# A change to a kernel

A Trainium2 kernel in raw Bass for eight cores. Each change is traced through the code before it is run; then its result is given, and at the end why.

## The inputs

From the reference program:

~~~python
kernel_name = 'mk_xattn_seq_d2_seqx_r8_94ce6d'
~~~

The reference program's inputs, by name, type and shape, before any split over the cores:

~~~text
x: float32 [4, 256, 256]
ctx_2048: float32 [4, 256, 256]
mask_BxS2_bf1: bool [4, 256]
L0_xattn_Wq: float32 [256, 256]
L0_xattn_Wk: float32 [256, 256]
L0_xattn_Wv: float32 [256, 256]
L0_xattn_Wo: float32 [256, 256]
L0_xattn_ln_gamma: float32 [256]
L0_xattn_ln_beta: float32 [256]
L0_xattn_gate: float32 [1]
L1_xattn_ln1_scale: float32 [256]
L1_xattn_ln1_offset: float32 [256]
L1_xattn_wq1: float32 [256, 2048]
L1_xattn_bq1: float32 [2048]
L1_xattn_wk1: float32 [256, 2048]
L1_xattn_bk1: float32 [2048]
L1_xattn_wv1: float32 [256, 2048]
L1_xattn_bv1: float32 [2048]
L1_xattn_wo1: float32 [2048, 256]
L1_xattn_bo1: float32 [256]
L1_xattn_bias_k1: float32 [1, 1, 16, 128]
L1_xattn_bias_v1: float32 [1, 1, 16, 128]
L1_xattn_ln2_scale: float32 [256]
L1_xattn_ln2_offset: float32 [256]
L1_xattn_wq2: float32 [256, 2048]
L1_xattn_bq2: float32 [2048]
L1_xattn_wk2: float32 [256, 2048]
L1_xattn_bk2: float32 [2048]
L1_xattn_wv2: float32 [256, 2048]
L1_xattn_bv2: float32 [2048]
L1_xattn_wo2: float32 [2048, 256]
L1_xattn_bo2: float32 [256]
L1_xattn_bias_k2: float32 [1, 1, 16, 128]
L1_xattn_bias_v2: float32 [1, 1, 16, 128]
L1_xattn_ln_mlp_scale: float32 [256]
L1_xattn_ln_mlp_offset: float32 [256]
L1_xattn_w_fc1: float32 [256, 1024]
L1_xattn_b_fc1: float32 [1024]
L1_xattn_w_fc2: float32 [1024, 256]
L1_xattn_b_fc2: float32 [256]
~~~

## The kernel

This version passes the check below. Parts that the changes do not touch are left out, as marked.

~~~python
from contextlib import ExitStack
import numpy as np
import concourse.bass as bass
from concourse import mybir
from concourse.alu_op_type import AluOpType as ALU
ACT = mybir.ActivationFunctionType
F32 = mybir.dt.float32
F32R = mybir.dt.float32r
U8 = mybir.dt.uint8
AX_X = mybir.AxisListType.X
P = 128
CORES = 8
BATCH, SEQ, HID = 4, 256, 256
QH = BATCH * SEQ // CORES // P
assert QH == 1
KT = HID // P
TT = SEQ // P
HEADS = 16
EPS = 1e-5
HD0 = HID // HEADS
SLOT0 = 32
HT0 = P // HD0
G0_PAIR = SLOT0 // HD0
# ... lines 24 to 26 left out
LAYERS = 2
HD = 128
SCALE = float(HD) ** -0.5
QUAD = 4
QW = QUAD * HD
QUADS = LAYERS * HEADS // QUAD
LQ = HEADS // QUAD
PAIRS = LAYERS * HEADS // 2
LP = HEADS // 2
TOK = SEQ + 1
KW = SEQ + 2
FF = 1024
FT = FF // P
WARM_UP = 10
VSLOTS = 4
PT_SLOTS = 4
WSLOTS = 2
W2_AT, W2_PARTS = 10, 4
C_LN = 0
NORMS = 4
C_GATE = C_LN + NORMS * 2 * KT
C_B1 = C_GATE + 1
C_OWN = C_B1 + FT
C_BQ = C_OWN + G0_PAIR
C_BK = C_BQ + LAYERS * HEADS
C_BIASK = C_BK + LAYERS * HEADS
C_BIASV = C_BIASK + LAYERS * HEADS
C_END = C_BIASV + LAYERS * HEADS
G0 = HEADS // 2
V, K, Q, A = "V", "K", "Q", "A"
GATED_FILL = {1: [(V, 0, 0)], 2: [(V, 0, 1)], 3: [(K, 0)], 4: [(K, 1)], 5: [(V, 1, 0)], 6: [(V, 1, 1)], 7: [(K, 2)],
              8: [(K, 3)], 9: [(V, 2, 0)]}
END_FILL = [
# ... lines 60 to 63 left out
STEP_FILL = {
# ... lines 65 to 67 left out
BETA_AT = {2: -8, 3: -5, 4: 0, 5: 1, 6: 7, 7: 9}
GATED_AT = -(G0 + 3)
ACT_HI = {-12: [(V, 0, 0), (V, 0, 1)], -10: [(K, 0, 0), (K, 0, 1)], -9: [(V, 1, 0)], -8: [(V, 1, 1)],
# ... lines 71 to 75 left out
POOL_LO = {-12: [(V, 0, 1)], -10: [(K, 0, 0), (K, 0, 1)], -9: [(V, 1, 0)],
# ... lines 77 to 95 left out
RING = projection_order()
RING_AT = {item: i for i, item in enumerate(RING)}
RING_BANKS = 3
def build_program(nc, x_rows, x_t, ctx_rows, ctx_t, mask_rows, cols, ident_in, w0q, w0k, w0v, w0o,
                  wv, wk, wq, wo, bv_rows, out_rows, w1, w2, out):
    with ExitStack() as ctx:
        def sb(name, shape, dt=F32, on=ctx):
            return on.enter_context(nc.sbuf_tensor(name, shape, dt))
        def sem(name):
            return ctx.enter_context(nc.semaphore(name))
        sc = ctx.enter_context(nc.psum_tensor("sc", [P, 2, 512], F32))
        pt_ps = ctx.enter_context(nc.psum_tensor("pt_ps", [P, 512], F32))
        a_ps = ctx.enter_context(nc.psum_tensor("a_ps", [P, 512], F32))
        o_ps = ctx.enter_context(nc.psum_tensor("o_ps", [P, 512], F32))
        ring = [ctx.enter_context(nc.psum_tensor(f"ring{i}", [P, 512], F32)) for i in range(RING_BANKS)]
        def ring_bank(item):
            return ring[RING_AT[item] % RING_BANKS]
        prm = sb("prm", [P, C_END])
        ident = sb("ident", [P, P])
        x = sb("x", [P, HID])
        xb = sb("xb", [P, HID])
        xn = sb("xn", [P, HID])
        zero, eps = sb("zero", [P, P]), sb("eps", [P, 1])
        hT = sb("hT", [P, KT, P])
        rows_b = sb("rows_b", [P, LAYERS + 1, HID])
        ln_st, ln_mv = sb("ln_st", [P, TT, 6]), sb("ln_mv", [P, TT, 2])
        ln_sd, ln_rstd = sb("ln_sd", [P, TT]), sb("ln_rstd", [P, TT])
        ct_raw = sb("ct_raw", [P, KT, SEQ])
        ctxH, ctxL = sb("ctxH", [P, KT, SEQ], F32R), sb("ctxL", [P, KT, SEQ], F32R)
        unread = sb("unread", [P, 2 * NORMS])
        told = sb("told", [P, 2])
        nb, sm, rs = sb("nb", [P, 2, 2]), sb("sm", [P, 2, 2]), sb("rs", [P, 2, 2])
        pr = sb("pr", [P, 2, 2, KW])
        pt = sb("pt", [P, PT_SLOTS, 512])
        wv_raw, wk_raw, wq_raw = [sb(n, [P, 2, KT * QW]) for n in ("wv_raw", "wk_raw", "wq_raw")]
        wo_raw = sb("wo_raw", [P, QUAD * HID])
        wvH, wvL = sb("wvH", [P, WSLOTS, KT, QW], F32R), sb("wvL", [P, WSLOTS, KT, QW], F32R)
# ... lines 133 to 136 left out
        beta_rows = nc.dram_tensor("beta_rows", (QUADS, QW), F32).ap()
# ... lines 138 to 141 left out
        kH, kL = sb("kH", [P, VSLOTS, QUAD, KW], F32R), sb("kL", [P, VSLOTS, QUAD, KW], F32R)
        v = sb("v", [P, VSLOTS, TT, QW])
        a_last = sb("a_last", [P, 2, P])
        aH, aL = sb("aH", [P, 2, 2, P], F32R), sb("aL", [P, 2, 2, P], F32R)
        gated = ctx.enter_context(ExitStack())
        rows_in = gated.enter_context(ExitStack())
        c_rows, c_n = sb("c_rows", [P, TT, HID], F32, rows_in), sb("c_n", [P, TT, HID], F32, rows_in)
        rows_in.close()
        s0 = sb("s0", [P, 2, 2, SEQ], F32, gated)
        xt_raw = sb("xt_raw", [P, KT, P], F32, gated)
        anT = sb("anT", [P, KT, SEQ], F32, gated)
        w0q_s, w0k_s, w0v_s = [sb(n, [P, KT, HID], F32, gated) for n in ("w0q_s", "w0k_s", "w0v_s")]
        w0o_s = sb("w0o_s", [P, NG0, HID], F32, gated)
        q0mH, q0mL = [sb(n, [P, G0_PAIR, KT * P], F32R, gated) for n in ("q0mH", "q0mL")]
        k0H, k0L = [sb(n, [P, KT, SEQ], F32R, gated) for n in ("k0H", "k0L")]
        v0p = sb("v0p", [P, TT, HEADS, SLOT0], F32, gated)
        mask8, maskb = sb("mask8", [P, SEQ], U8, gated), sb("maskb", [P, SEQ], F32, gated)
        a0 = sb("a0", [P, NG0, P], F32, gated)
        gated.close()
        w1_s = sb("w1_s", [P, KT, FF])
        w2_s, w2H, w2L = sb("w2_s", [P, FT, HID]), sb("w2H", [P, FT, HID], F32R), sb("w2L", [P, FT, HID], F32R)
        gel = wq_raw[:, 0].rearrange("p (f q) -> p f q", q=P)
        gelH, gelL = [t[:, 0].rearrange("p k (f q) -> p (k f) q", q=P) for t in (wvH, wvL)]
        res = sb("res", [P, HID])
        d_crows = sem("d_crows")
        d_xt, d_w0q, d_prm, d_ident, d_w0k, d_w0v, d_w0o = [
            sem("d_" + n) for n in ("xt", "w0q", "prm", "ident", "w0k", "w0v", "w0o")]
        d_ct, d_mask, d_x, d_rows, d_w1, d_w2, d_out = [
            sem("d_" + n) for n in ("ct", "mask", "x", "rows", "w1", "w2", "out")]
        d_wv, d_wk, d_wq, d_beta = [[sem(f"d_{n}{i}") for i in range(2)] for n in ("wv", "wk", "wq", "beta")]
        d_bv, d_rows_out = sem("d_bv"), sem("d_rows_out")
        d_wo = [sem(f"d_wo{h}") for h in range(2)]
        c_hi, c_lo = sem("c_hi"), sem("c_lo")
        wv_hi, wv_lo, wk_hi, wk_lo = [
            [sem(f"{n}{i}") for i in range(WSLOTS)] for n in ("wv_hi", "wv_lo", "wk_hi", "wk_lo")]
        wo_hi, wo_lo = sem("wo_hi"), sem("wo_lo")
        beta_done, kb_diff, kb_scaled, kb_hi, kb_lo, kb_in = [
            sem(n) for n in ("beta_done", "kb_diff", "kb_scaled", "kb_hi", "kb_lo", "kb_in")]
        ln_stat, ln_agg, ln_dev, ln_rs, ln_xn, ln_tr, ln_aff = [
            sem(n) for n in ("ln_stat", "ln_agg", "ln_dev", "ln_rs", "ln_xn", "ln_tr", "ln_aff")]
        consts = sem("consts")
        q0_mm, q0m_hi, q0m_lo, k0_mm, k0_hi, k0_lo, v0_mm, v0_zero, v0_cp = [
            sem(n) for n in ("q0_mm", "q0m_hi", "q0m_lo", "k0_mm", "k0_hi", "k0_lo",
                             "v0_mm", "v0_zero", "v0_cp")]
        mask_s, mask_ready, gate_t, a0_cp, o0_mm = [
            sem(n) for n in ("mask_s", "mask_ready", "gate_t", "a0_cp", "o0_mm")]
# ... lines 188 to 194 left out
        as_f32 = lambda ap: ap.bitcast(F32)
        def w2_part(tile, i):
            f = FT // W2_PARTS
            return tile[:, i * f:(i + 1) * f, :]
        def context_bank(kt):
            return (ring_bank("LN0"), pt_ps)[kt]
        def gated_head(k, h):
            return k // 2 * HG0 + k % 2 + 2 * h
        def three_passes(pe, dst, lhs, rhs, first, last):
            pe.matmul(dst, lhs[0], rhs[0], start=first, stop=False)
            pe.matmul(dst, lhs[0], rhs[1], start=False, stop=False)
            return pe.matmul(dst, lhs[1], rhs[0], start=False, stop=last)
# ... lines 207 to 220 left out
        def split_count(n, halves):
            return n // WSLOTS * 2 + halves
        def heads_bank(p, h):
            hh = h if p == PAIRS - 1 else p % 2 * 2 + h
            return (ring_bank((A, p)) if p == PAIRS - 1 else a_ps)[:, hh * P:(hh + 1) * P]
        def half(ap, h):
            return ap[:, h * 512:(h + 1) * 512]
        def flat(ap):
            return ap.rearrange("p a b -> p (a b)")
        block = ctx.enter_context(nc.Block())
        @block.sync
        def _(sp):
            def load_wv(n):
                if n >= 2:
                    sp.wait_ge(wv_hi[(n - 2) % WSLOTS], split_count(n - 2, 2))
                    sp.wait_ge(wv_lo[(n - 2) % WSLOTS], split_count(n - 2, 2))
                sp.dma_start(wv_raw[:, n % 2, :], wv[n]).then_inc(d_wv[n % 2], 16)
            def load_wk(n):
                if n >= 2:
                    sp.wait_ge(wk_hi[(n - 2) % WSLOTS], split_count(n - 2, 2))
                    sp.wait_ge(wk_lo[(n - 2) % WSLOTS], split_count(n - 2, 2))
                sp.dma_start(wk_raw[:, n % 2, :], wk[n]).then_inc(d_wk[n % 2], 16)
            def load_beta(n):
                if n >= 2:
                    sp.wait_ge(v_add, TT * (n - 2) + TT)
                if n == 0:
                    sp.wait_ge(d_rows_out, 16)
                src = beta_rows[n]
                sp.dma_start(beta[:, n % 2, :], bass.AP(tensor=src.tensor, offset=src.offset,
                                                        ap=[[0, P], [1, QW]])).then_inc(d_beta[n % 2], 16)
            def load_wq(n):
                if n >= 2:
                    sp.wait_ge(q_mm, 2 * (n - 2) + 2)
                sp.dma_start(wq_raw[:, n % 2, :], wq[n]).then_inc(d_wq[n % 2], 16)
            def load_wo(n, h):
                if n >= 1:
                    sp.wait_ge(wo_hi, 2 * n + h - 1)
                    sp.wait_ge(wo_lo, 2 * n + h - 1)
                sp.dma_start(half(wo_raw, h), half(wo[n], h)).then_inc(d_wo[h], 16)
            def load_x():
                sp.dma_start(x[:, :], x_rows).then_inc(d_x, 16)
            def load_rows():
                sp.dma_start(flat(rows_b[:, :, :]), bass.AP(tensor=out_rows.tensor, offset=out_rows.offset,
                                                            ap=[[0, P], [1, (LAYERS + 1) * HID]])).then_inc(d_rows, 16)
            def load_w1():
                sp.wait_ge(x_add, 1)
                sp.dma_start(flat(w1_s[:, :, :]), w1).then_inc(d_w1, 16)
            def load_w2():
                sp.wait_ge(x_add, 1)
                sp.dma_start(flat(w2_s[:, :, :]), w2).then_inc(d_w2, 16)
            sp.dma_start(flat(c_rows[:, :, :]), ctx_rows).then_inc(d_crows, 16)
            sp.dma_start(ident[:, :], ident_in).then_inc(d_ident, 16)
            sp.dma_start(flat(bv_s[:, :, :]), bv_rows).then_inc(d_bv, 16)
            sp.dma_start(prm[:, :], cols).then_inc(d_prm, 16)
            sp.dma_start(mask8[:, :], mask_rows).then_inc(d_mask, 16)
            sp.dma_start(flat(xt_raw[:, :, :]), x_t).then_inc(d_xt, 16)
            sp.dma_start(flat(w0q_s[:, :, :]), w0q).then_inc(d_w0q, 16)
            sp.dma_start(flat(w0k_s[:, :, :]), w0k).then_inc(d_w0k, 16)
            sp.dma_start(flat(w0v_s[:, :, :]), w0v).then_inc(d_w0v, 16)
            sp.dma_start(flat(ct_raw[:, :, :]), ctx_t).then_inc(d_ct, 16)
            sp.wait_ge(beta_done, 1)
            sp.dma_start(beta_rows, beta_s[:, :]).then_inc(d_rows_out, 16)
            load_wv(0)
            load_wk(0)
            load_wv(1)
            load_beta(0)
            load_wk(1)
            load_beta(1)
            sp.dma_start(flat(w0o_s[:, :, :]), w0o).then_inc(d_w0o, 16)
            done_at = {item[:2]: step for step in sorted(POOL_LO) for item in POOL_LO[step]}
            later = [(2 * (n - 1) + h, load_wo, n, h) for n in range(1, QUADS) for h in range(2)]
            for n in range(2, QUADS):
                later += [(done_at[V, n - 2], load_wv, n), (BETA_AT[n], load_beta, n),
                          (done_at[K, n - 2], load_wk, n), (2 * (n - 2) - 1, load_wq, n)]
            later += [(-8, load_wq, 0), (-6, load_wq, 1), (-5, load_wo, 0, 0), (-5, load_wo, 0, 1)]
            later += [(7.5, load_w2), (9, load_w1), (-7.5, load_x), (-4.5, load_rows)]
            for step, load, *quad in sorted(later, key=lambda entry: entry[0]):
                load(*quad)
            sp.wait_ge(f2_add, 1)
            sp.dma_start(out, res[:, :]).then_inc(d_out, 16)
            sp.wait_ge(d_out, 16)
        @block.tensor
        def _(pe):
            def take_bank(item):
                i = RING_AT[item]
                if i >= RING_BANKS:
                    pe.wait_ge(*released(RING[i - RING_BANKS]))
                return ring_bank(item)
            def norm_transposes(i):
                pe.wait_ge(ln_xn, TT + i)
                for kt in range(KT):
                    mm = pe.transpose(pt_ps[:, kt * P:(kt + 1) * P], xn[:, kt * P:(kt + 1) * P], ident[:, :])
                mm.then_inc(ln_tr, 1)
            def project_v(n, tt):
                dst = take_bank((V, n, tt))
                pe.wait_ge(wv_lo[n % WSLOTS], split_count(n, 2))
                for kt in range(KT):
                    t = slice(tt * P, (tt + 1) * P)
                    w = n % WSLOTS
                    mm = three_passes(pe, dst[:, :], (ctxH[:, kt, t], ctxL[:, kt, t]),
                                      (wvH[:, w, kt, :], wvL[:, w, kt, :]), kt == 0, kt == KT - 1)
                mm.then_inc(v_mm, 1)
            def project_k(p):
                dst = take_bank((K, p))
                n = p // 2
                pe.wait_ge(wk_lo[n % WSLOTS], split_count(n, 2))
                for h in range(2):
                    for kt in range(KT):
                        c = (p % 2 * 2 + h) * HD
                        mm = three_passes(pe, dst[:, h * SEQ:(h + 1) * SEQ],
                                          (wkH[:, n % WSLOTS, kt, c:c + HD], wkL[:, n % WSLOTS, kt, c:c + HD]),
                                          (ctxH[:, kt, :], ctxL[:, kt, :]), kt == 0, kt == KT - 1)
                mm.then_inc(k_mm, 1)
            def project_q(p):
                dst = take_bank((Q, p))
                n = p // 2
                pe.wait_ge(d_wq[n % 2], 16 * (n // 2 + 1))
                pe.wait_ge(ln_aff, KT * (p // LP + 2))
                for h in range(2):
                    for kt in range(KT):
                        c = kt * QW + (p % 2 * 2 + h) * HD
                        mm = pe.matmul(dst[:, h * P:(h + 1) * P], wq_raw[:, n % 2, c:c + HD], hT[:, kt, :],
                                       start=kt == 0, stop=kt == KT - 1)
                mm.then_inc(q_mm, 1)
            def fill(items):
                for item in items:
                    if item[0] == V:
                        project_v(*item[1:])
                    else:
                        project_k(*item[1:])
            def keep_warm(products):
                for _ in range(products):
                    pe.matmul(sc[:, 0, 0:P], zero[:, :], zero[:, :], start=True, stop=True)
            pe.wait_ge(consts, 1)
            keep_warm(WARM_UP)
            pe.wait_ge(d_ident, 16)
            for tt in range(TT):
                pe.wait_ge(ln_xn, tt + 1)
                for kt in range(KT):
                    mm = pe.transpose(context_bank(kt)[:, tt * P:(tt + 1) * P], c_n[:, tt, kt * P:(kt + 1) * P],
                                      ident[:, :])
            mm.then_inc(ln_tr, 1)
            pe.wait_ge(d_xt, 16)
            pe.wait_ge(d_w0q, 16)
            for t in range(KT):
                for kt in range(KT):
                    mm = pe.matmul(ring_bank("Q0")[:, t * P:(t + 1) * P], w0q_s[:, kt, t * P:(t + 1) * P],
                                   xt_raw[:, kt, :], start=kt == 0, stop=kt == KT - 1)
            mm.then_inc(q0_mm, 1)
            def gated_keys(t):
                if t == 0:
                    pe.wait_ge(d_w0k, 16)
                    pe.wait_ge(ln_aff, KT)
                else:
                    pe.wait_ge(k0_lo, t)
                for kt in range(KT):
                    mm = pe.matmul(ring_bank("K0")[:, t * SEQ:(t + 1) * SEQ], w0k_s[:, kt, t * P:(t + 1) * P],
                                   anT[:, kt, :], start=kt == 0, stop=kt == KT - 1)
                mm.then_inc(k0_mm, 1)
            def gated_rows():
                dst = a_ps
                pe.wait_ge(d_w0v, 16)
                for tt in range(TT):
                    for kt in range(KT):
                        mm = pe.matmul(dst[:, tt * HID:(tt + 1) * HID], anT[:, kt, tt * P:(tt + 1) * P],
                                       w0v_s[:, kt, :], start=kt == 0, stop=kt == KT - 1)
                mm.then_inc(v0_mm, 1)
            def transposes(s):
                pe.wait_ge(s_norm, s + 1)
                if s >= 1:
                    pe.wait_ge(pt_cp, s)
                for h in range(2):
                    for tt in range(TT):
                        c = (h * TT + tt) * P
                        mm = pe.transpose(pt_ps[:, c:c + P], pr[:, s % 2, h, tt * P:(tt + 1) * P], ident[:, :])
                mm.then_inc(t_mm, 1)
            def gated_scores(k):
                if k == 0:
                    pe.wait_ge(q0m_lo, G0_PAIR)
                else:
                    pe.wait_ge(s_max, k)
# ... lines 402 to 424 left out
            def gated_output(g):
                if g == 0:
                    pe.wait_ge(d_w0o, 16)
                pe.wait_ge(a0_cp, g + 1)
                mm = pe.matmul(o_ps[:, 0:HID], a0[:, g, :], w0o_s[:, g, :], start=g == 0, stop=g == NG0 - 1)
                if g == NG0 - 1:
                    mm.then_inc(o0_mm, 1)
            gated_keys(0)
            gated_rows()
            for k in range(G0 + 2):
                if k >= 2:
                    transposes(k - 2)
                if k == 1:
                    gated_keys(1)
                    gated_scores(k)
                    pe.wait_ge(c_lo, 1)
                fill(GATED_FILL.get(k, []))
                if k < G0 and k != 1:
# ... lines 443 to 463 left out
            def values(p):
                n = p // 2
                pe.wait_ge(pt_cp, G0 + p + 1)
                pe.wait_ge(v_add, TT * n + TT)
                if p == 0:
                    pe.wait_ge(a0_cp, NG0)
# ... lines 470 to 544 left out
            keep_warm(4)
            pe.wait_ge(d_w1, 16)
            for i in range(FT // 2):
                dst = take_bank(("F", i))
# ... lines 549 to 564 left out
        def _(act):
            def norm_affine(i, kt, dst, src):
                act.wait_ge(ln_tr, i + 1)
                c = C_LN + i * 2 * KT + kt
                act.activation(dst, src, ACT.Identity, bias=prm[:, c + KT:c + KT + 1],
                               scale=prm[:, c:c + 1]).then_inc(ln_aff, 1)
            def gated_keys_hi(t):
                act.wait_ge(k0_mm, t + 1)
                act.activation(k0H[:, t, :], ring_bank("K0")[:, t * SEQ:(t + 1) * SEQ], ACT.Copy).then_inc(k0_hi, 1)
            def load_table(func, i):
                act.activation(unread[:, i:i + 1], eps[:, :], func)
            def norm_deviation(i):
                tiles = TT if i == 0 else 1
                act.wait_ge(ln_agg, TT + i)
                act.activation(ln_sd[:, 0:tiles], ln_mv[:, 0:tiles, 1], ACT.Sqrt,
                               bias=eps[:, :]).then_inc(ln_dev, 1)
            def splits_hi(step):
                for kind, n, h in ACT_HI.get(step, []):
                    raw, hi, loaded, done, used = {
                        V: (wv_raw, wvH, d_wv, wv_hi, v_mm), K: (wk_raw, wkH, d_wk, wk_hi, k_mm)}[kind]
                    act.wait_ge(loaded[n % 2], 16 * (n // 2 + 1))
                    if n >= WSLOTS:
                        act.wait_ge(used, 2 * (n - WSLOTS) + 2)
                    act.activation(half(flat(hi[:, n % WSLOTS]), h), half(raw[:, n % 2, :], h),
                                   ACT.Copy).then_inc(done[n % WSLOTS], 1)
            def exponentials(s, src, scale, width):
                act.wait_ge(s_max, s + 1)
                if s >= 2:
                    act.wait_ge(t_mm, s - 1)
                    act.wait_ge(s_rs, s - 1)
                for h in range(2):
                    e = act.activation(pr[:, s % 2, h, 0:width], src[:, h, 0:width], ACT.Exp,
                                       bias=nb[:, s % 2, h:h + 1], scale=scale, accum_out=sm[:, s % 2, h:h + 1])
                e.then_inc(s_exp, 1)
            def copy_transposed(s):
                act.wait_ge(t_mm, s + 1)
                if s >= PT_SLOTS:
                    act.wait_ge(pv_mm, s - PT_SLOTS + 1)
                act.activation(pt[:, s % PT_SLOTS, :], pt_ps[:, :], ACT.Copy).then_inc(pt_cp, 1)
            def key_hi(p):
                act.wait_ge(k_mm, p + 1)
                n = p // 2
                if n >= VSLOTS:
                    act.wait_ge(s_mm, G0 + 2 * (n - VSLOTS) + 2)
                act.activation(kH[:, n % VSLOTS, p % 2 * 2:p % 2 * 2 + 2, 0:SEQ],
                               ring_bank((K, p))[:, :].rearrange("p (h t) -> p h t", h=2),
                               ACT.Copy, scale=SCALE).then_inc(k_hi, 1)
            def query_hi(p):
                act.wait_ge(q_mm, p + 1)
                if p >= 2:
                    act.wait_ge(s_mm, G0 + p - 1)
                for h in range(2):
                    c = C_BQ + 2 * p + h
                    act.activation(qH[:, p % 2, h, :], ring_bank((Q, p))[:, h * P:(h + 1) * P], ACT.Identity,
                                   bias=prm[:, c:c + 1]).then_inc(q_hi, 1)
            def values_hi(p):
                act.wait_ge(pv_mm, G0 + p + 1)
                if p >= 2:
                    act.wait_ge(o_mm, p - 1)
                for h in range(2):
                    c = C_BIASV + 2 * p + h
                    dst = aH[:, p % 2, h, :] if p < PAIRS - 1 else a_last[:, h, :]
                    act.activation(dst, heads_bank(p, h), ACT.Identity, bias=prm[:, c:c + 1]).then_inc(a_hi, 1)
            def fill_hi(items):
                for item in items:
                    if item[0] == K:
                        key_hi(item[1])
            act.wait_ge(consts, 2)
            load_table(ACT.Sqrt, 0)
            norm_deviation(0)
            load_table(ACT.Exp, 1)
            act.wait_ge(d_prm, 16)
            act.activation(prm[:, C_GATE:C_GATE + 1], prm[:, C_GATE:C_GATE + 1], ACT.Tanh).then_inc(gate_t, 1)
            act.wait_ge(kb_scaled, 1)
            act.activation(kbH[:, :], kb_s[:, :], ACT.Copy).then_inc(kb_hi, 1)
            norm_affine(0, 0, anT[:, 0, :], context_bank(0)[:, 0:SEQ])
            act.wait_ge(d_ct, 16)
            for kt in range(KT):
                act.activation(ctxH[:, kt, :], ct_raw[:, kt, :], ACT.Copy).then_inc(c_hi, 1)
            gated_keys_hi(0)
            splits_hi(GATED_AT - 1)
            for k in range(G0 + 3):
                if k >= 4 and k % 2 == 0:
                    g = (k - 4) // 2
                    act.wait_ge(pv_mm, k - 2)
                    act.activation(a0[:, g, :], a_ps[:, g * P:(g + 1) * P], ACT.Copy).then_inc(a0_cp, 1)
                if 2 <= k < G0 + 2:
                    copy_transposed(k - 2)
                if k == 1:
                    gated_keys_hi(1)
                fill_hi(GATED_FILL.get(k - 1, []))
                splits_hi(GATED_AT + k)
# ... lines 657 to 696 left out
            for f in range(FT):
                act.wait_ge(f1_mm, f // 2 + 1)
                act.activation(gel[:, f, :], ring_bank(("F", f // 2))[:, f % 2 * P:(f % 2 + 1) * P], ACT.Gelu,
                               bias=prm[:, C_B1 + f:C_B1 + f + 1]).then_inc(f1_gelu, 1)
        @block.vector
        def _(dve):
            def norm(i, srcs, dsts, done):
                for t, src in enumerate(srcs):
                    if i == 0:
                        dve.wait_ge(d_crows, 16)
                    dve.bn_stats(ln_st[:, t, :], src).then_inc(ln_stat, 1)
                dve.wait_ge(ln_stat, done + len(srcs))
                for t in range(len(srcs)):
                    dve.bn_aggr(ln_mv[:, t, :], ln_st[:, t, :]).then_inc(ln_agg, 1)
                t = len(srcs)
                dve.wait_ge(ln_dev, i + 1)
                dve.reciprocal(ln_rstd[:, 0:t], ln_sd[:, 0:t]).then_inc(ln_rs, 1)
                dve.wait_ge(ln_rs, i + 1)
                for t, (src, dst) in enumerate(zip(srcs, dsts)):
                    dve.tensor_scalar(dst, src, ln_mv[:, t, 0:1], ln_rstd[:, t:t + 1],
                                      ALU.subtract, ALU.mult).then_inc(ln_xn, 1)
            def maxima(p):
                s = G0 + p
                dve.wait_ge(s_mm, s + 1)
                dve.wait_ge(s_exp, s - 1)
                dve.tensor_reduce(nb[:, s % 2, :], sc[:, :, 0:TOK], AX_X, ALU.max, negate=True).then_inc(s_max, 1)
            def normalise(s):
                dve.wait_ge(s_exp, s + 1)
                dve.reciprocal(rs[:, s % 2, :], sm[:, s % 2, :]).then_inc(s_rs, 1)
                dve.wait_ge(s_rs, s + 1)
                for h in range(2):
                    t = dve.tensor_scalar(pr[:, s % 2, h, 0:SEQ], pr[:, s % 2, h, 0:SEQ],
                                          rs[:, s % 2, h:h + 1], None, ALU.mult, ALU.add, accum_out=told[:, h:h + 1])
                t.then_inc(s_norm, 1)
            def value_add(n, tt):
                dve.wait_ge(v_mm, TT * n + tt + 1)
                dve.wait_ge(d_beta[n % 2], 16 * (n // 2 + 1))
                if n >= VSLOTS:
                    dve.wait_ge(pv_mm, G0 + 2 * (n - VSLOTS) + 2)
                dve.tensor_tensor(v[:, n % VSLOTS, tt, :], ring_bank((V, n, tt))[:, :], beta[:, n % 2, :],
                                  ALU.add).then_inc(v_add, 1)
            def key_lo(p):
                n = p // 2
                dve.wait_ge(k_hi, p + 1)
                hh = p % 2 * 2
                dve.scalar_tensor_tensor(kL[:, n % VSLOTS, hh:hh + 2, 0:SEQ],
                                         ring_bank((K, p))[:, :].rearrange("p (h t) -> p h t", h=2), SCALE,
                                         as_f32(kH[:, n % VSLOTS, hh:hh + 2, 0:SEQ]),
                                         ALU.mult, ALU.subtract).then_inc(k_lo, 1)
            def query_lo(p):
                dve.wait_ge(q_hi, 2 * p + 2)
                for h in range(2):
                    c = C_BQ + 2 * p + h
                    dve.scalar_tensor_tensor(qL[:, p % 2, h, :], ring_bank((Q, p))[:, h * P:(h + 1) * P],
                                             prm[:, c:c + 1], as_f32(qH[:, p % 2, h, :]),
                                             ALU.add, ALU.subtract).then_inc(q_lo, 1)
            def values_lo(p):
                dve.wait_ge(a_hi, 2 * p + 2)
                for h in range(2):
                    c, hh = C_BIASV + 2 * p + h, p % 2 * 2 + h
                    dve.scalar_tensor_tensor(aL[:, p % 2, h, :], a_ps[:, hh * P:(hh + 1) * P], prm[:, c:c + 1],
                                             as_f32(aH[:, p % 2, h, :]), ALU.add, ALU.subtract).then_inc(a_lo, 1)
            def split_wo_hi(n, h):
                dve.wait_ge(d_wo[h], 16 * (n + 1))
                if n >= 2:
                    dve.wait_ge(o_mm, 2 * (n - 2) + 2)
                dve.tensor_copy(half(flat(woH[:, n % 2]), h), half(wo_raw[:, :], h)).then_inc(wo_hi, 1)
            def fill_lo(items):
                for item in items:
                    if item[0] == V:
                        value_add(*item[1:])
                    else:
                        key_lo(item[1])
            def mask_queries():
                src = ring_bank("Q0")[:, 0:KT * P]
                for i in range(G0_PAIR):
                    dve.tensor_scalar(q0mH[:, i, :], src, prm[:, C_OWN + i:C_OWN + i + 1], None,
                                      ALU.mult).then_inc(q0m_hi, 1)
                for i in range(G0_PAIR):
                    dve.wait_ge(q0m_hi, i + 1)
                    dve.scalar_tensor_tensor(q0mL[:, i, :], src, prm[:, C_OWN + i:C_OWN + i + 1],
                                             as_f32(q0mH[:, i, :]), ALU.mult, ALU.subtract).then_inc(q0m_lo, 1)
            def gated_keys_lo(t):
                dve.wait_ge(k0_hi, t + 1)
                dve.tensor_tensor(k0L[:, t, :], ring_bank("K0")[:, t * SEQ:(t + 1) * SEQ], as_f32(k0H[:, t, :]),
                                  ALU.subtract).then_inc(k0_lo, 1)
            def gated_values_copy():
                dve.wait_ge(v0_zero, 1)
                dve.wait_ge(v0_mm, 1)
                dve.tensor_copy(v0p[:, :, :, 0:HD0].rearrange("p t h d -> p (t h) d"),
                                a_ps[:, :].rearrange("p (n d) -> p n d", d=HD0)).then_inc(v0_cp, 1)
            def gated_maxima(k):
                dve.wait_ge(s_mm, k + 1)
                if k >= 2:
                    dve.wait_ge(s_exp, k - 1)
                for h in range(2):
                    t = dve.tensor_tensor_reduce(
                        out=s0[:, k % 2, h, :], in0=sc[:, h, 0:SEQ], in1=maskb[:, :],
                        scale=-1.0, scalar=3.0e38, op0=ALU.add, op1=ALU.min, accum_out=nb[:, k % 2, h:h + 1])
                t.then_inc(s_max, 1)
            dve.memset(zero[:, :], 0.0).then_inc(consts, 1)
            dve.memset(eps[:, :], EPS).then_inc(consts, 1)
            norm(0, [c_rows[:, t, :] for t in range(TT)], [c_n[:, t, :] for t in range(TT)], 0)
            dve.wait_ge(d_prm, 16)
            dve.wait_ge(ln_tr, 1)
            dve.tensor_scalar(anT[:, 1, :], context_bank(1)[:, 0:SEQ], prm[:, C_LN + 1:C_LN + 2],
                              prm[:, C_LN + KT + 1:C_LN + KT + 2], ALU.mult, ALU.add).then_inc(ln_aff, 1)
            dve.wait_ge(d_mask, 16)
            dve.tensor_copy(maskb[:, :], mask8[:, :]).then_inc(mask_s, 1)
            dve.wait_ge(mask_s, 1)
            dve.tensor_scalar(maskb[:, :], maskb[:, :], 1.0, 3.0e38, ALU.subtract, ALU.mult).then_inc(mask_s, 1)
            dve.wait_ge(mask_s, 2)
            dve.tensor_scalar(maskb[:, :], maskb[:, :], 10.0, None, ALU.mult).then_inc(mask_ready, 1)
            dve.wait_ge(mask_ready, 1)
            dve.wait_ge(q0_mm, 1)
            mask_queries()
            gated_keys_lo(0)
            gated_maxima(0)
            dve.wait_ge(wv_hi[0], 1)
            dve.tensor_tensor(half(flat(wvL[:, 0]), 0), half(wv_raw[:, 0, :], 0), as_f32(half(flat(wvH[:, 0]), 0)),
                              ALU.subtract).then_inc(wv_lo[0], 1)
            gated_values_copy()
            for k in range(G0):
                if k >= 1:
                    gated_maxima(k)
                fill_lo(GATED_FILL.get(k - 1, []))
                if k == 1:
                    gated_keys_lo(1)
                normalise(k)
            for k in range(G0 - 1, G0 + 2):
                fill_lo(GATED_FILL.get(k, []))
            fill_lo(END_FILL[0]["values"])
            dve.wait_ge(d_x, 16)
            dve.wait_ge(gate_t, 1)
            for l in range(LAYERS):
                first, last = l * LP, (l + 1) * LP - 1
                if l == 0:
                    dve.wait_ge(o0_mm, 1)
                    dve.scalar_tensor_tensor(x[:, :], o_ps[:, 0:HID], prm[:, C_GATE:C_GATE + 1], x[:, :],
                                             ALU.mult, ALU.add).then_inc(x_add, 1)
                else:
                    dve.wait_ge(o_mm, l * LP)
                    dve.wait_ge(xb_add, l)
                    dve.tensor_tensor(x[:, :], o_ps[:, 0:HID], xb[:, :], ALU.add).then_inc(x_add, 1)
                dve.wait_ge(x_add, l + 1)
                norm(l + 1, [x[:, :]], [xn[:, :]], TT + l)
# ... lines 843 to 845 left out
                for p in range(first, min(last + 2, PAIRS - 2)):
# ... lines 847 to 858 left out
                    if W2_AT <= p < W2_AT + W2_PARTS:
                        i = p - W2_AT
                        dve.wait_ge(d_w2, 16)
                        dve.tensor_copy(w2_part(w2H, i), w2_part(w2_s, i)).then_inc(w2_hi, 1)
                    if p == last + 1:
# ... lines 864 to 881 left out
            for kt in range(KT):
                dve.tensor_scalar(hT[:, kt, :], pt_ps[:, kt * P:(kt + 1) * P],
                                  prm[:, c + kt:c + kt + 1], prm[:, c + KT + kt:c + KT + kt + 1],
                                  ALU.mult, ALU.add).then_inc(ln_aff, 1)
            dve.wait_ge(d_rows, 16)
            dve.tensor_tensor(xb[:, :], o_ps[:, 0:HID], rows_b[:, LAYERS, :], ALU.add).then_inc(xb_add, 1)
            for i in range(FT // 2):
                f = slice(2 * i, 2 * i + 2)
                dve.wait_ge(f1_gelu, 2 * i + 2)
                dve.tensor_copy(gelH[:, f, :], gel[:, f, :]).then_inc(gel_hi, 1)
                dve.wait_ge(gel_hi, i + 1)
                dve.tensor_tensor(gelL[:, f, :], gel[:, f, :], as_f32(gelH[:, f, :]), ALU.subtract).then_inc(gel_lo, 1)
            dve.wait_ge(xb_add, LAYERS + 1)
            dve.wait_ge(f2_mm, 1)
            dve.tensor_tensor(res[:, :], o_ps[:, 0:HID], xb[:, :], ALU.add).then_inc(f2_add, 1)
        @block.gpsimd
        def _(pool):
            def key_bias(n):
                if n >= VSLOTS:
                    pool.wait_ge(s_mm, G0 + 2 * (n - VSLOTS) + 2)
                for dst, src in ((kH, kbH), (kL, kbL)):
                    t = pool.tensor_scalar(dst[:, n % VSLOTS, :, SEQ:KW],
                                           as_f32(src[:, n * QUAD:(n + 1) * QUAD]).unsqueeze(2).to_broadcast(
                                               [P, QUAD, KW - SEQ]), 1.0, 1.0, ALU.mult, ALU.mult)
                t.then_inc(kb_in, 1)
            def splits_lo(step):
                for kind, n, h in POOL_LO.get(step, []):
                    raw, hi, lo, ready, done = {
                        V: (wv_raw, wvH, wvL, wv_hi, wv_lo), K: (wk_raw, wkH, wkL, wk_hi, wk_lo)}[kind]
                    pool.wait_ge(ready[n % WSLOTS], split_count(n, h + 1))
                    pool.tensor_tensor(half(flat(lo[:, n % WSLOTS]), h), half(raw[:, n % 2, :], h),
                                       as_f32(half(flat(hi[:, n % WSLOTS]), h)),
                                       ALU.subtract).then_inc(done[n % WSLOTS], 1)
            def split_wo_lo(n, h):
                pool.wait_ge(wo_hi, 2 * n + h + 1)
                if n >= 2:
                    pool.wait_ge(o_mm, 2 * (n - 2) + 2)
                pool.tensor_tensor(half(flat(woL[:, n % 2]), h), half(wo_raw[:, :], h),
                                   as_f32(half(flat(woH[:, n % 2]), h)), ALU.subtract).then_inc(wo_lo, 1)
            pool.memset(v0p[:, :, :, :], 0.0).then_inc(v0_zero, 1)
            pool.wait_ge(d_bv, 16)
            pool.tensor_tensor(beta_s[:, :], bv_s[:, 0, :], bv_s[:, 1, :], ALU.subtract).then_inc(beta_done, 1)
            pool.wait_ge(d_prm, 16)
            pool.tensor_tensor(kb_d[:, :], prm[:, C_BIASK:C_BIASK + LAYERS * HEADS],
                               prm[:, C_BK:C_BK + LAYERS * HEADS], ALU.subtract).then_inc(kb_diff, 1)
            pool.wait_ge(kb_diff, 1)
            pool.tensor_scalar(kb_s[:, :], kb_d[:, :], SCALE, 1.0, ALU.mult, ALU.mult).then_inc(kb_scaled, 1)
            pool.wait_ge(kb_hi, 1)
            pool.tensor_tensor(kbL[:, :], kb_s[:, :], as_f32(kbH[:, :]), ALU.subtract).then_inc(kb_lo, 1)
            pool.wait_ge(c_hi, KT)
            pool.tensor_tensor(ctxL[:, :, :], ct_raw[:, :, :], as_f32(ctxH[:, :, :]), ALU.subtract).then_inc(c_lo, 1)
            splits_lo(GATED_AT - 1)
            for k in range(-GATED_AT):
                splits_lo(GATED_AT + k)
                if k == 2:
                    pool.wait_ge(kb_lo, 1)
                    for n in range(VSLOTS):
                        key_bias(n)
            pool.wait_ge(d_rows, 16)
            for l in range(LAYERS):
                for p in range(l * LP, (l + 1) * LP):
                    if p < PAIRS - 1:
                        split_wo_lo(p // 2, p % 2)
                    if p % LP == 0:
                        pool.wait_ge(x_add, l + 1)
                        pool.tensor_tensor(xb[:, :], x[:, :], rows_b[:, l, :], ALU.add).then_inc(xb_add, 1)
                    splits_lo(p)
                    if W2_AT <= p < W2_AT + W2_PARTS:
                        i = p - W2_AT
                        pool.wait_ge(w2_hi, i + 1)
                        pool.tensor_tensor(w2_part(w2L, i), w2_part(w2_s, i), as_f32(w2_part(w2H, i)),
                                           ALU.subtract).then_inc(w2_lo, 1)
                    if p % 2 == 1 and VSLOTS <= p // 2 + VSLOTS < QUADS:
                        key_bias(p // 2 + VSLOTS)
def _by_partition(a):
    n = a.shape[0] // P
    return a.reshape(n, P, a.shape[1]).transpose(1, 0, 2).reshape(P, -1)
# ... lines 959 to 962 left out
    cols = []
# ... lines 964 to 972 left out
    cols = np.concatenate(cols, axis=1)
    assert cols.shape == (P, C_END)
    w0o = np.zeros((HG0, SLOT0, NG0, HID), np.float32)
    w0o[:, :HD0] = f["L0_xattn_Wo"].T.reshape(NG0, HG0, HD0, HID).transpose(1, 2, 0, 3)
    def quads(name):
        w = np.stack(layer(name)).reshape(LAYERS, KT, P, LQ, QW)
        return w.transpose(0, 3, 2, 1, 4).reshape(QUADS, P, KT * QW)
# ... lines 980 to 993 left out
        rows = f["x"][b, q * P:(q + 1) * P]
        mask = f["mask_BxS2_bf1"][b:b + 1].view(np.uint8)
# ... lines 996 to 999 left out
def kernel(**inputs):
    import concourse.bacc as bacc
    from concourse.bass_utils import run_bass_kernel_spmd
    nc = bacc.Bacc("TRN2", target_bir_lowering=False, num_devices=CORES)
    maps = _layout(inputs)
    args = {name: nc.dram_tensor(name, a.shape, mybir.dt.from_np(a.dtype), kind="ExternalInput").ap()
            for name, a in maps[0].items()}
    out = nc.dram_tensor("out", (P, HID), F32, kind="ExternalOutput").ap()
    build_program(nc, **args, out=out)
    r = run_bass_kernel_spmd(nc, maps, core_ids=list(range(CORES)))
    return np.stack([r.results[c]["out"] for c in range(CORES)]).reshape(BATCH, SEQ, HID)
~~~

## The check

Each version is built for the chip and then run in the instruction-level simulator with its race detector on. The run must end, and the outputs must be finite and agree with the reference within bounds. A version can fail by a data race, a semaphore race, a deadlock, NaN or inf, wrong values, a read of memory that it has not written, or a refusal by the build. The simulator fills memory that was never written with NaN and refuses most reads of bytes that still belong to an earlier tile.

## Change 1, to the kernel above

~~~diff
--- before.py
+++ after.py
@@ -120,7 +120,6 @@
         rows_b = sb("rows_b", [P, LAYERS + 1, HID])
         ln_st, ln_mv = sb("ln_st", [P, TT, 6]), sb("ln_mv", [P, TT, 2])
         ln_sd, ln_rstd = sb("ln_sd", [P, TT]), sb("ln_rstd", [P, TT])
-        ct_raw = sb("ct_raw", [P, KT, SEQ])
         ctxH, ctxL = sb("ctxH", [P, KT, SEQ], F32R), sb("ctxL", [P, KT, SEQ], F32R)
         unread = sb("unread", [P, 2 * NORMS])
         told = sb("told", [P, 2])
@@ -148,7 +147,7 @@
         c_rows, c_n = sb("c_rows", [P, TT, HID], F32, rows_in), sb("c_n", [P, TT, HID], F32, rows_in)
         rows_in.close()
         s0 = sb("s0", [P, 2, 2, SEQ], F32, gated)
-        xt_raw = sb("xt_raw", [P, KT, P], F32, gated)
+        xt = sb("xt", [P, KT, P], F32, gated)
         anT = sb("anT", [P, KT, SEQ], F32, gated)
         w0q_s, w0k_s, w0v_s = [sb(n, [P, KT, HID], F32, gated) for n in ("w0q_s", "w0k_s", "w0v_s")]
         w0o_s = sb("w0o_s", [P, NG0, HID], F32, gated)
@@ -163,11 +162,11 @@
         gel = wq_raw[:, 0].rearrange("p (f q) -> p f q", q=P)
         gelH, gelL = [t[:, 0].rearrange("p k (f q) -> p (k f) q", q=P) for t in (wvH, wvL)]
         res = sb("res", [P, HID])
-        d_crows = sem("d_crows")
-        d_xt, d_w0q, d_prm, d_ident, d_w0k, d_w0v, d_w0o = [
-            sem("d_" + n) for n in ("xt", "w0q", "prm", "ident", "w0k", "w0v", "w0o")]
-        d_ct, d_mask, d_x, d_rows, d_w1, d_w2, d_out = [
-            sem("d_" + n) for n in ("ct", "mask", "x", "rows", "w1", "w2", "out")]
+        d_crows, d_w0q, d_prm, d_w0k, d_w0v, d_w0o = [
+            sem("d_" + n) for n in ("crows", "w0q", "prm", "w0k", "w0v", "w0o")]
+        d_mask, d_x, d_rows, d_w1, d_w2, d_out = [
+            sem("d_" + n) for n in ("mask", "x", "rows", "w1", "w2", "out")]
+        ident_in_place, c_tr, x_tr, x_cp = [sem(n) for n in ("ident_in_place", "c_tr", "x_tr", "x_cp")]
         d_wv, d_wk, d_wq, d_beta = [[sem(f"d_{n}{i}") for i in range(2)] for n in ("wv", "wk", "wq", "beta")]
         d_bv, d_rows_out = sem("d_bv"), sem("d_rows_out")
         d_wo = [sem(f"d_wo{h}") for h in range(2)]
@@ -257,8 +256,6 @@
                     sp.wait_ge(wo_hi, 2 * n + h - 1)
                     sp.wait_ge(wo_lo, 2 * n + h - 1)
                 sp.dma_start(half(wo_raw, h), half(wo[n], h)).then_inc(d_wo[h], 16)
-            def load_x():
-                sp.dma_start(x[:, :], x_rows).then_inc(d_x, 16)
             def load_rows():
                 sp.dma_start(flat(rows_b[:, :, :]), bass.AP(tensor=out_rows.tensor, offset=out_rows.offset,
                                                             ap=[[0, P], [1, (LAYERS + 1) * HID]])).then_inc(d_rows, 16)
@@ -269,18 +266,16 @@
                 sp.wait_ge(x_add, 1)
                 sp.dma_start(flat(w2_s[:, :, :]), w2).then_inc(d_w2, 16)
             sp.dma_start(flat(c_rows[:, :, :]), ctx_rows).then_inc(d_crows, 16)
-            sp.dma_start(ident[:, :], ident_in).then_inc(d_ident, 16)
+            sp.dma_start(flat(w0q_s[:, :, :]), w0q).then_inc(d_w0q, 16)
+            sp.dma_start(x[:, :], x_rows).then_inc(d_x, 16)
+            sp.dma_start(prm[:, :], cols).then_inc(d_prm, 16)
             sp.dma_start(flat(bv_s[:, :, :]), bv_rows).then_inc(d_bv, 16)
-            sp.dma_start(prm[:, :], cols).then_inc(d_prm, 16)
+            sp.dma_start(flat(w0k_s[:, :, :]), w0k).then_inc(d_w0k, 16)
             sp.dma_start(mask8[:, :], mask_rows).then_inc(d_mask, 16)
-            sp.dma_start(flat(xt_raw[:, :, :]), x_t).then_inc(d_xt, 16)
-            sp.dma_start(flat(w0q_s[:, :, :]), w0q).then_inc(d_w0q, 16)
-            sp.dma_start(flat(w0k_s[:, :, :]), w0k).then_inc(d_w0k, 16)
             sp.dma_start(flat(w0v_s[:, :, :]), w0v).then_inc(d_w0v, 16)
-            sp.dma_start(flat(ct_raw[:, :, :]), ctx_t).then_inc(d_ct, 16)
+            load_wv(0)
             sp.wait_ge(beta_done, 1)
             sp.dma_start(beta_rows, beta_s[:, :]).then_inc(d_rows_out, 16)
-            load_wv(0)
             load_wk(0)
             load_wv(1)
             load_beta(0)
@@ -293,7 +288,7 @@
                 later += [(done_at[V, n - 2], load_wv, n), (BETA_AT[n], load_beta, n),
                           (done_at[K, n - 2], load_wk, n), (2 * (n - 2) - 1, load_wq, n)]
             later += [(-8, load_wq, 0), (-6, load_wq, 1), (-5, load_wo, 0, 0), (-5, load_wo, 0, 1)]
-            later += [(7.5, load_w2), (9, load_w1), (-7.5, load_x), (-4.5, load_rows)]
+            later += [(5, load_w2), (7, load_w1), (-4.5, load_rows)]
             for step, load, *quad in sorted(later, key=lambda entry: entry[0]):
                 load(*quad)
             sp.wait_ge(f2_add, 1)
@@ -353,19 +348,29 @@
                     pe.matmul(sc[:, 0, 0:P], zero[:, :], zero[:, :], start=True, stop=True)
             pe.wait_ge(consts, 1)
             keep_warm(WARM_UP)
-            pe.wait_ge(d_ident, 16)
+            pe.wait_ge(ident_in_place, 1)
+            pe.wait_ge(d_crows, 16)
+            for kt in range(KT):
+                for tt in range(TT):
+                    c = kt * SEQ + tt * P
+                    mm = pe.transpose(o_ps[:, c:c + P], c_rows[:, tt, kt * P:(kt + 1) * P], ident[:, :])
+            mm.then_inc(c_tr, 1)
+            pe.wait_ge(d_x, 16)
+            for kt in range(KT):
+                mm = pe.transpose(sc[:, 1, kt * P:(kt + 1) * P], x[:, kt * P:(kt + 1) * P], ident[:, :])
+            mm.then_inc(x_tr, 1)
             for tt in range(TT):
                 pe.wait_ge(ln_xn, tt + 1)
                 for kt in range(KT):
                     mm = pe.transpose(context_bank(kt)[:, tt * P:(tt + 1) * P], c_n[:, tt, kt * P:(kt + 1) * P],
                                       ident[:, :])
             mm.then_inc(ln_tr, 1)
-            pe.wait_ge(d_xt, 16)
+            pe.wait_ge(x_cp, 1)
             pe.wait_ge(d_w0q, 16)
             for t in range(KT):
                 for kt in range(KT):
                     mm = pe.matmul(ring_bank("Q0")[:, t * P:(t + 1) * P], w0q_s[:, kt, t * P:(t + 1) * P],
-                                   xt_raw[:, kt, :], start=kt == 0, stop=kt == KT - 1)
+                                   xt[:, kt, :], start=kt == 0, stop=kt == KT - 1)
             mm.then_inc(q0_mm, 1)
             def gated_keys(t):
                 if t == 0:
@@ -635,13 +640,16 @@
             load_table(ACT.Exp, 1)
             act.wait_ge(d_prm, 16)
             act.activation(prm[:, C_GATE:C_GATE + 1], prm[:, C_GATE:C_GATE + 1], ACT.Tanh).then_inc(gate_t, 1)
+            act.wait_ge(c_tr, 1)
+            act.activation(flat(ctxH[:, :, :]), o_ps[:, :], ACT.Copy).then_inc(c_hi, 1)
+            norm_affine(0, 0, anT[:, 0, :], context_bank(0)[:, 0:SEQ])
+            act.wait_ge(q0_mm, 1)
+            for i in range(G0_PAIR):
+                act.activation(q0mH[:, i, :], ring_bank("Q0")[:, 0:KT * P], ACT.Copy,
+                               scale=prm[:, C_OWN + i:C_OWN + i + 1]).then_inc(q0m_hi, 1)
+            gated_keys_hi(0)
             act.wait_ge(kb_scaled, 1)
             act.activation(kbH[:, :], kb_s[:, :], ACT.Copy).then_inc(kb_hi, 1)
-            norm_affine(0, 0, anT[:, 0, :], context_bank(0)[:, 0:SEQ])
-            act.wait_ge(d_ct, 16)
-            for kt in range(KT):
-                act.activation(ctxH[:, kt, :], ct_raw[:, kt, :], ACT.Copy).then_inc(c_hi, 1)
-            gated_keys_hi(0)
             splits_hi(GATED_AT - 1)
             for k in range(G0 + 3):
                 if k >= 4 and k % 2 == 0:
@@ -769,11 +777,8 @@
                         key_lo(item[1])
             def mask_queries():
                 src = ring_bank("Q0")[:, 0:KT * P]
+                dve.wait_ge(q0m_hi, G0_PAIR)
                 for i in range(G0_PAIR):
-                    dve.tensor_scalar(q0mH[:, i, :], src, prm[:, C_OWN + i:C_OWN + i + 1], None,
-                                      ALU.mult).then_inc(q0m_hi, 1)
-                for i in range(G0_PAIR):
-                    dve.wait_ge(q0m_hi, i + 1)
                     dve.scalar_tensor_tensor(q0mL[:, i, :], src, prm[:, C_OWN + i:C_OWN + i + 1],
                                              as_f32(q0mH[:, i, :]), ALU.mult, ALU.subtract).then_inc(q0m_lo, 1)
             def gated_keys_lo(t):
@@ -797,24 +802,22 @@
             dve.memset(zero[:, :], 0.0).then_inc(consts, 1)
             dve.memset(eps[:, :], EPS).then_inc(consts, 1)
             norm(0, [c_rows[:, t, :] for t in range(TT)], [c_n[:, t, :] for t in range(TT)], 0)
+            dve.wait_ge(x_tr, 1)
+            dve.tensor_copy(flat(xt[:, :, :]), sc[:, 1, 0:KT * P]).then_inc(x_cp, 1)
             dve.wait_ge(d_prm, 16)
             dve.wait_ge(ln_tr, 1)
             dve.tensor_scalar(anT[:, 1, :], context_bank(1)[:, 0:SEQ], prm[:, C_LN + 1:C_LN + 2],
                               prm[:, C_LN + KT + 1:C_LN + KT + 2], ALU.mult, ALU.add).then_inc(ln_aff, 1)
-            dve.wait_ge(d_mask, 16)
-            dve.tensor_copy(maskb[:, :], mask8[:, :]).then_inc(mask_s, 1)
-            dve.wait_ge(mask_s, 1)
-            dve.tensor_scalar(maskb[:, :], maskb[:, :], 1.0, 3.0e38, ALU.subtract, ALU.mult).then_inc(mask_s, 1)
-            dve.wait_ge(mask_s, 2)
-            dve.tensor_scalar(maskb[:, :], maskb[:, :], 10.0, None, ALU.mult).then_inc(mask_ready, 1)
-            dve.wait_ge(mask_ready, 1)
-            dve.wait_ge(q0_mm, 1)
+            dve.wait_ge(c_hi, 1)
+            dve.tensor_tensor(flat(ctxL[:, :, :]), o_ps[:, :], as_f32(flat(ctxH[:, :, :])),
+                              ALU.subtract).then_inc(c_lo, 1)
             mask_queries()
             gated_keys_lo(0)
-            gated_maxima(0)
             dve.wait_ge(wv_hi[0], 1)
             dve.tensor_tensor(half(flat(wvL[:, 0]), 0), half(wv_raw[:, 0, :], 0), as_f32(half(flat(wvH[:, 0]), 0)),
                               ALU.subtract).then_inc(wv_lo[0], 1)
+            dve.wait_ge(mask_ready, 1)
+            gated_maxima(0)
             gated_values_copy()
             for k in range(G0):
                 if k >= 1:
@@ -826,7 +829,6 @@
             for k in range(G0 - 1, G0 + 2):
                 fill_lo(GATED_FILL.get(k, []))
             fill_lo(END_FILL[0]["values"])
-            dve.wait_ge(d_x, 16)
             dve.wait_ge(gate_t, 1)
             for l in range(LAYERS):
                 first, last = l * LP, (l + 1) * LP - 1
@@ -918,9 +920,18 @@
                     pool.wait_ge(o_mm, 2 * (n - 2) + 2)
                 pool.tensor_tensor(half(flat(woL[:, n % 2]), h), half(wo_raw[:, :], h),
                                    as_f32(half(flat(woH[:, n % 2]), h)), ALU.subtract).then_inc(wo_lo, 1)
+            pool.wait_ge(consts, 1)
+            pool.affine_select(ident[:, :], zero[:, :], [[-1, P]], ALU.not_equal, 1.0, base=0,
+                               channel_multiplier=1).then_inc(ident_in_place, 1)
             pool.memset(v0p[:, :, :, :], 0.0).then_inc(v0_zero, 1)
             pool.wait_ge(d_bv, 16)
             pool.tensor_tensor(beta_s[:, :], bv_s[:, 0, :], bv_s[:, 1, :], ALU.subtract).then_inc(beta_done, 1)
+            pool.wait_ge(d_mask, 16)
+            pool.tensor_copy(maskb[:, :], mask8[:, :]).then_inc(mask_s, 1)
+            pool.wait_ge(mask_s, 1)
+            pool.tensor_scalar(maskb[:, :], maskb[:, :], 1.0, 3.0e38, ALU.subtract, ALU.mult).then_inc(mask_s, 1)
+            pool.wait_ge(mask_s, 2)
+            pool.tensor_scalar(maskb[:, :], maskb[:, :], 10.0, None, ALU.mult).then_inc(mask_ready, 1)
             pool.wait_ge(d_prm, 16)
             pool.tensor_tensor(kb_d[:, :], prm[:, C_BIASK:C_BIASK + LAYERS * HEADS],
                                prm[:, C_BK:C_BK + LAYERS * HEADS], ALU.subtract).then_inc(kb_diff, 1)
@@ -928,8 +939,6 @@
             pool.tensor_scalar(kb_s[:, :], kb_d[:, :], SCALE, 1.0, ALU.mult, ALU.mult).then_inc(kb_scaled, 1)
             pool.wait_ge(kb_hi, 1)
             pool.tensor_tensor(kbL[:, :], kb_s[:, :], as_f32(kbH[:, :]), ALU.subtract).then_inc(kb_lo, 1)
-            pool.wait_ge(c_hi, KT)
-            pool.tensor_tensor(ctxL[:, :, :], ct_raw[:, :, :], as_f32(ctxH[:, :, :]), ALU.subtract).then_inc(c_lo, 1)
             splits_lo(GATED_AT - 1)
             for k in range(-GATED_AT):
                 splits_lo(GATED_AT + k)
~~~

### Trace

**Step 1. The diff in order.**
- Buffers: `ct_raw` (2 KiB a partition) goes. `xt_raw` becomes `xt` with the same shape and place.
- Semaphores: `d_xt`, `d_ident` and `d_ct` go; `ident_in_place`, `c_tr`, `x_tr`, `x_cp` come. `d_crows` is made in a list.
- SP: `load_x` becomes a direct early DMA. The ident, x_t and ctx_t loads go. `load_wv(0)` moves before the `beta_done` wait. w2 moves from 7.5 to 5, w1 from 9 to 7.
- PE: four transposes of `c_rows` into `o_ps`, two of `x` into `sc[:, 1]`. Q0 reads `xt`.
- ACT: `ctxH` from `o_ps`, `q0mH` from the Q0 bank; `kbH` moves later.
- DVE: `x_cp` copy and `ctxL` come. The mask work, `q0mH` and the `d_x` wait go. `gated_maxima(0)` moves after the wvL half.
- Pool: `affine_select` into `ident`, three mask operations; `ctxL` goes.

**Step 2. Identity.** `pool.wait_ge(consts, 1)` follows the first DVE memset, the one that writes `zero`. The expression is p - j. Where it is not 0 the zero input stays; where it is 0 the fill 1.0 goes in. That is the identity, `[P, P]` in SBUF on Pool. PE has `pe.wait_ge(ident_in_place, 1)` before its first transpose, and every later use of `ident` is further down PE's stream.

**Step 3. Context transposes.** The columns are c = kt*256 + tt*128: 0, 128, 256, 384, so 512 fp32, exactly one bank. Block (kt, tt) holds c_rows[j, tt, kt*128+p] at partition p, column j. With `_by_partition`, row tt*128+j of the context sits there, so `o_ps` read as [P, KT, SEQ] is the transposed context. The body of `_layout` is partly left out; that `ctx_t` was the plain transpose of the same rows rests on the names. No group accumulates across these blocks, so clearing the bank's written bits costs nothing.

**Step 4. Who touches `o_ps`?** ACT waits `c_tr` 1, reads, and increments `c_hi` to 1. DVE waits `c_hi` 1, reads, and increments `c_lo`. ACT and DVE reading one bank at once would be a collision, by the Trainium skill's PSUM page; the `c_hi` wait separates them. The next writer is `gated_output(0)`, which needs `a0_cp` 1, and ACT produces that only at k = 4. PE passes `pe.wait_ge(c_lo, 1)` at k = 1. Ordered.

**Step 5. `c_hi` count.** It formerly reached KT = 2, waited by Pool. That wait left with the Pool operation, and the only printed waiter now wants 1. The first projections, `GATED_FILL[1]`, come after the `c_lo` wait, and that covers `ctxH` through `c_hi`.

**Step 6. `x` and `sc` bank 1.** PE waits `d_x` 16, transposes into columns 0 to 255, increments `x_tr`. DVE waits it and copies to `xt` (256 columns, flat 256). PE waits `x_cp` before Q0. Warm-up writes only `sc[:, 0]`. Could `gated_scores(0)` overwrite bank 1 during the copy? PE has passed `x_cp` by then. Could DVE update `x` without `d_x`? Its wait on `x_tr` 1 follows PE's `d_x` wait, so the DMA write and PE's read both lie before the first `x_add`. Pool reads `x` after `x_add`.

**Step 7. Overlaid SBUF.** `c_rows` and `c_n` are 2 KiB each, closed before `s0`, which is 2*2*256*4 = 4096 bytes. So `s0` lies exactly over both, and `xt` starts after them; early writing of `xt` is harmless. The new PE read of `c_rows` must precede the first `s0` write in `gated_maxima(0)`. DVE reaches it after `c_hi`, which follows `c_tr`. The `c_n` reads are covered by DVE's `ln_tr` wait.

**Step 8. `q0mH` on ACT.** ACT waits `q0_mm` 1, having already passed `d_prm`. The two activations write 256 columns each, scaled by the [P,1] own column; the Trainium skill's ScalarE page allows a per-partition pointer for scale. F32R output from Copy matches the form of `kH`. DVE waits `q0m_hi` 2 before either low half, so the two do not read the bank together. `q0m_lo` 2 therefore also implies that ACT is done. `released` is left out, but a release of Q0 by `q0m_lo` stays sufficient.

**Step 9. A cycle in the opening?** PE: ident, crows, x, then `ln_xn` 2 (DVE norm, needing ACT's `ln_dev`). ACT gives `ln_dev` before its `c_tr` wait. DVE then needs `x_tr` (already issued by PE), `ln_tr`, and `c_hi` (ACT after `c_tr`). ACT needs `ln_tr`, then `q0_mm`, which needs `x_cp`, then `k0_mm` 1, which needs `ln_aff` 2: ACT's one and DVE's one, both earlier. DVE `mask_queries` needs `q0m_hi` 2, given before ACT waits `k0_mm`. No cycle.

**Step 10. `kbH` moved, maxima moved.** DVE's wvL half needs `wv_hi[0]` 1, from ACT's step -12, which sits behind `kb_scaled`. Pool gives `kb_scaled` after consts, `d_bv`, `d_mask` and `d_prm` only, then waits `kb_hi`, which ACT gives without Pool's further help. `load_wv(0)` has no wait. ACT reaches step -12 with no need of `s_max`, so delaying `gated_maxima(0)` cannot lock it. SP's `beta_done` needs Pool with `d_bv`, whose DMA is issued earlier.

**Step 11. Mask on Pool.** Operands are SBUF only. uint8 is copied to fp32; (m-1)*3e38 and then *10 give 0 or -inf, the former arithmetic. In-place steps are separated by `mask_s` 1 and 2. DVE waits `mask_ready` before the maxima. One doubt: the other printed Pool `tensor_scalar` calls give two operations, this third one gives `None`. The Trainium skill does not say that Pool needs a second operation, so this remains a small build risk, as does the positional form of `affine_select`.

**Step 12. w2 and w1 earlier.** Both still wait `x_add` 1, reached before layer 0's step 0. `o0_mm` stands behind the gated reads, and Pool's mask accesses precede `mask_ready` and so `x_add`. `xt` was read before `q0_mm`. Loads sorted after step 5 serve later steps, so blocking SP there until `x_add` 1 closes no cycle; END_FILL and POOL_LO are partly left out.

**Step 13. `wv_lo[0]`.** DVE adds one and Pool one; PE waits 2. Unchanged by the reordering.

**Step 14. Weighing.** No fault was found. The riskiest new access is the `o_ps` bank shared by PE, ACT and DVE, closed by `dve.wait_ge(c_hi, 1)` and `pe.wait_ge(c_lo, 1)`. What remains is operand legality on Pool and ACT, and the unseen layout. The forecast is a pass.

Verdict before the run: it passes the check (chance of passing: 84 in 100).

### Result

The version passed the check.

## Why change 1 passed

A near version failed with a data race:

~~~text
PsumBankConflict: PSUM bank conflict (core 0): DVE READ(ring0) and the earlier Activation READ(ring0) both use PSUM bank 5, partitions 0-31, and nothing orders them: the earlier instruction is Activation instruction #8 and engine DVE is only synchronized with Activation instructions through #7.
Prior Instruction I-1445 : ACT Activation out=[dt.float32r@q0mH_set+256:[[512, 128], [1, 256]]] in=[dt.float32@ring0_set:[[512, 128], [1, 256]], 0, dt.float32@prm_set+26:[[155, 128], [1, 1]], 0] func=ActivationFunctionType.Copy  update:S[q0m_hi]++1
[cut]
~~~

From that version to this one:

~~~diff
--- before.py
+++ after.py
@@ -778,6 +778,6 @@
             def mask_queries():
                 src = ring_bank("Q0")[:, 0:KT * P]
+                dve.wait_ge(q0m_hi, G0_PAIR)
                 for i in range(G0_PAIR):
-                    dve.wait_ge(q0m_hi, i + 1)
                     dve.scalar_tensor_tensor(q0mL[:, i, :], src, prm[:, C_OWN + i:C_OWN + i + 1],
                                              as_f32(q0mH[:, i, :]), ALU.mult, ALU.subtract).then_inc(q0m_lo, 1)
~~~

The likeliest place to break was the Q0 bank, `ring_bank("Q0")`. Before the change DVE made both halves of the masked queries, so one engine read that bank. Now ACT writes `q0mH` from it in G0_PAIR = SLOT0 // HD0 = 2 activations, each adding 1 to `q0m_hi`, and DVE reads the same bank for `q0mL`.

The line that keeps it right is `dve.wait_ge(q0m_hi, G0_PAIR)`, placed before the loop: both activations are complete before DVE's first read.

The near version waited `dve.wait_ge(q0m_hi, i + 1)` inside the loop. At i = 0 the value 1 proves only the first activation. The message names the second one (output `q0mH_set+256`, Activation #8), with DVE synchronized only through #7, and DVE's read of ring0, PSUM bank 5. As a data dependence the old wait was sufficient, since `q0mH[:, 0, :]` was ready; only the bank was shared.

The deciding rule is in the message and in the Trainium skill's PSUM page: two engines may not use one bank and quadrant together, reads against reads included. By that page the near version could raise `PSUM_COLLISION` on a chip and return wrong data; not run there.

The trace in hindsight. Step 8 decided it: DVE waits `q0m_hi` 2 before either low half, so the two engines do not read the bank together. Step 4 made the same check for `o_ps`. Step 14 names `o_ps` as riskiest, while the near failure lay in the Q0 bank that step 8 had closed.

The pass settles step 11's doubts for the build: Pool's `tensor_scalar` with `None` and the positional `affine_select` are accepted. It also supports step 3's guess about `ctx_t`. Steps 3, 8 and 12 rested partly on left-out lines: `_layout`, `released`, END_FILL and POOL_LO.

To carry over. When one of two reads of a PSUM bank moves to another engine, check that the reader waits for all of the other engine's accesses to that bank, not only for the one that produced its operand.
